# A change to a kernel

A Trainium2 kernel in raw Bass. Each change is traced through the code before it is run; then its result is given, and at the end why.

## The inputs

From the reference program:

~~~python
kernel_name = 'mk_adaln_ffn_d2_seqx_r4_bd91c2'
~~~

The reference program's inputs, by name, type and shape:

~~~text
x: float32 [128, 64, 1024]
cond_128: float32 [128, 128]
fside_S_0: float32 [64]
L0_cond_W0: float32 [128, 128]
L0_cond_b0: float32 [128]
L0_cond_W1: float32 [128, 128]
L0_cond_b1: float32 [128]
L0_cond_W2: float32 [128, 8]
L0_cond_b2: float32 [8]
L0_cond_weight: float32 [8, 64, 64, 1]
L0_cond_bias_k: float32 [8, 64]
L0_ffn_W_base: float32 [1024, 1024]
L0_ffn_b_base: float32 [1024]
L0_ffn_W_gate: float32 [8, 1024]
L0_ffn_W_thr: float32 [1, 1024]
L0_ffn_b_thr: float32 [1]
L0_ffn_A: float32 [8, 16, 1024]
L0_ffn_B: float32 [8, 1024, 16]
L1_cond_weight: float32 [64, 16, 9]
L1_cond_c_weight: float32 [64, 128]
L1_ffn_gate_w: float32 [8, 1024]
L1_ffn_base_w: float32 [1024, 1024]
L1_ffn_base_b: float32 [1024]
L1_ffn_lora_A: float32 [8, 16, 1024]
L1_ffn_lora_B: float32 [8, 1024, 16]
~~~

## The kernel

This version passes the check below. Parts that the changes do not touch are left out, as marked.

~~~python
import concourse.bass as bass
from concourse import mybir
from contextlib import ExitStack
F32 = mybir.dt.float32
F32R = mybir.dt.float32r
U32 = mybir.dt.uint32
ALU = mybir.AluOpType
ACT = mybir.ActivationFunctionType
AX = mybir.AxisListType
P = 128
C = 64
H = 1024
KT = H // P
HB = 512
E_, R_ = 8, 16
ER = E_ * R_
NAG = (ER + E_ + 2, ER + E_)
G, GC = 4, 16
TAPS, REACH = 9, 4
BR = 8
Q = H // BR
EIGHTHS = ((0, 3), (3, 6), (6, 8))
BANK0 = tuple(a * H // BR for a, _ in EIGHTHS)
UP_EIGHTHS = (0, 1, 2, 6, 3, 4, 5, 7)
BANKN = tuple((b - a) * H // BR for a, b in EIGHTHS)
NW = H + NAG[0]
BG = P // GC
HALF_B = BG // 2
SHIFT_ROWS = ((0, 112), (112, P - 1))
SHIFTS = 2 * 16 * len(SHIFT_ROWS)
MODES = 8
MIX_AFTER = (0, 1, 2, 3)
MIX_AFTER_FIRST = (1, 3, 4, 5)
TURN_AFTER, UP_AFTER = 4, 5
PIECES = 4
NC = 4
CH = H // NC
def bcast(ap, axis, n):
    v = ap.unsqueeze(axis)
    shape = list(v.shape)
    shape[axis] = n
    return v.broadcast_to(shape)
def build(nc, x, condw, condr, mixw, l0w, l0b, l0B, convw, l1w, l1b, l1B, out):
    NT = x.shape[0]
    STEPS = NT // P
    x1 = nc.dram_tensor("x1_scratch", [NT, H], F32).ap()
    rows = nc.dram_tensor("row_scratch", [2, STEPS, P], F32).ap()
    atts = nc.dram_tensor("att_scratch", [2, STEPS, MODES], F32).ap()
    with ExitStack() as ctx:
        def sb(name, shape, dt=F32):
            return ctx.enter_context(nc.sbuf_tensor(name, shape, dt))
        def sem(name):
            return ctx.enter_context(nc.semaphore(name))
        stage = sb("stage", [P, KT, NW])
        Whi, Wlo = sb("Whi", [P, KT, NW], F32R), sb("Wlo", [P, KT, NW], F32R)
        Bhi, Blo = sb("Bhi", [P, 2, H], F32R), sb("Blo", [P, 2, H], F32R)
        CT = sb("CT", [P, G, 2, 2, P], F32R)
        shifted = sb("shifted", [P, 2, BR, HALF_B * GC])
        bias = sb("bias", [P, H])
        Xraw = sb("Xraw", [P, 2, H])
        Xhi, Xlo = sb("Xhi", [P, H], F32R), sb("Xlo", [P, H], F32R)
        Y = sb("Y", [P, H])
        Yhi, Ylo = sb("Yhi", [P, 2, H], F32R), sb("Ylo", [P, 2, H], F32R)
        res = sb("res", [P, 2, H])
        outb = sb("outb", [P, 2, H])
# ... lines 66 to 71 left out
        M = sb("M", [P, 2, P], F32R)
# ... lines 73 to 85 left out
        psB = ctx.enter_context(nc.psum_tensor("psB", [P, 6, HB], F32))
        psT = ctx.enter_context(nc.psum_tensor("psT", [P, 2, HB], F32))
        psG, psW = psB[:, 0, :], psB[:, 1, :]
        def turned(par):
            return psB[:, 3 * par + 2, BANKN[2]:BANKN[2] + P]
# ... lines 91 to 108 left out
        b0_in, bias_in = sem("b0_in"), sem("bias_in")
        w_in = [sem(f"w_in{k}") for k in range(KT)]
        l1s_in, conv_zero, conv_in = sem("l1s_in"), sem("conv_zero"), sem("conv_in")
        ident_zero, consts = sem("ident_zero"), sem("consts")
        mm_cond, act_cond, dve_cond = sem("mm_cond"), sem("act_cond"), sem("dve_cond")
        cond_out, att_in = sem("cond_out"), sem("att_in")
        w_hi, w_lo, w_loP = sem("w_hi"), sem("w_lo"), sem("w_loP")
        s_hi, s_lo, s_loP = sem("s_hi"), sem("s_lo"), sem("s_loP")
        base_tile = sem("base_tile")
        x_loaded = [sem(f"x_loaded{p}") for p in range(2)]
        g_loaded = [sem(f"g_loaded{p}") for p in range(2)]
        r_loaded = [sem(f"r_loaded{p}") for p in range(2)]
        row_loaded = [sem(f"row_loaded{p}") for p in range(2)]
        stored = [sem(f"stored{p}") for p in range(2)]
        side_zero, side_out, side_in, y_sum = sem("side_zero"), sem("side_out"), sem("side_in"), sem("y_sum")
        x_hi, x_lo = sem("x_hi"), sem("x_lo")
        prod_ready, agg_ready, m_hi, m_lo = sem("prod_ready"), sem("agg_ready"), sem("m_hi"), sem("m_lo")
        mixed, y_part, y_chunk, yhi_half, ylo_half = sem("mixed"), sem("y_part"), sem("y_chunk"), sem("yhi_half"), sem("ylo_half")
        base_done, ag_copied = sem("base_done"), sem("ag_copied")
        nmax_ready, exp_ready, gate0 = sem("nmax_ready"), sem("exp_ready"), sem("gate0")
        m8_ready, diff_ready, exp2_ready, gate1 = sem("m8_ready"), sem("diff_ready"), sem("exp2_ready"), sem("gate1")
        hw_ready, tr_done, ht_hi, ht_lo = sem("hw_ready"), sem("tr_done"), sem("ht_hi"), sem("ht_lo")
        wts_ready, up_done = sem("wts_ready"), sem("up_done")
        res_ready, rest_added, o_done = sem("res_ready"), sem("rest_added"), sem("o_done")
        def as_f32(ap):
            return ap.bitcast(F32)
        def y_half(ap, layer, h):
            if layer == 0:
                return ap[:, h * HB:(h + 1) * HB]
            return ap.rearrange("p (t n) -> p t n", t=BR)[:, :, h * HALF_B * GC:(h + 1) * HALF_B * GC]
        def run(eng, step):
            def layer(n):
                return n // STEPS if 0 <= n < 2 * STEPS else None
            def peeled(n):
                step(n // 2, n % 2, *(layer(n + d) for d in (-1, 0, 1, 2)))
            for lay in range(2):
                first = lay * STEPS
                peeled(first)
                peeled(first + 1)
                with eng.Fori(first // 2 + 1, (first + STEPS) // 2 - 1) as j:
                    step(j, 0, lay, lay, lay, lay)
                    step(j, 1, lay, lay, lay, lay)
                peeled(first + STEPS - 2)
                peeled(first + STEPS - 1)
        def before(j, par):
            return (j, 0) if par else (j - 1, 1)
        def after(j, par):
            return (j + 1, 0) if par else (j, 1)
        block = ctx.enter_context(nc.Block())
        @block.sync
        def _(sp):
            def load_x(j, par, layer):
                n = 2 * j + par
                if layer == 0:
                    sp.dma_start(Xraw[:, par, 0:H], x[bass.ds(n * P, P), :]).then_inc(x_loaded[par], 16)
                else:
                    dst = Xraw[:, par, :].rearrange("p (b q) -> p b q", b=BG)
                    m = n - STEPS
                    src = x1[bass.ds(m * P, P), :].rearrange("(b i) (r q) -> r i b q", b=BG, r=BR)
                    for r in range(BR):
                        sp.dma_start(dst[r * GC:(r + 1) * GC, :, :], src[r]).then_inc(g_loaded[par], 16)
                sp.dma_start(row[:, par, :], rows[layer, bass.ds(n - layer * STEPS, 1), :].rearrange("a t -> (a t)")
                             .partition_broadcast(P)).then_inc(row_loaded[par], 16)
            sp.dma_start(conds, condw).then_inc(cond_in, 16)
            sp.dma_start(Xraw[:, 0, 0:H], x[0:P, :]).then_inc(x_loaded[0], 16)
            def load_w(ks):
                for k in ks:
                    sp.dma_start(stage[:, k, 0:NW - 1], l0w[k * P:(k + 1) * P, :]).then_inc(w_in[k], 16)
            load_w(range(0, 1))
            sp.wait_ge(dve_cond, 4)
# ... lines 179 to 191 left out
            load_w(range(3, 5))
            sp.dma_start(Xraw[:, 1, 0:H], x[P:2 * P, :]).then_inc(x_loaded[1], 16)
            load_w(range(5, KT))
            sp.dma_start(b0raw, l0B).then_inc(b0_in, 16)
            sp.dma_start(bias[:, :], l0b.partition_broadcast(P)).then_inc(bias_in, 16)
            def step(j, par, lay0, lay, lay1, lay2):
                n = 2 * j + par
                if lay2 is not None:
                    sp.wait_ge(x_hi, n + 1)
                    sp.wait_ge(x_lo, n + 1)
                    if lay == 0:
                        sp.wait_ge(res_ready, n + 1)
                    sp.wait_ge(y_chunk, NC * n + NC)
                    if lay2 == 1:
                        sp.wait_ge(stored[par], 16 * (j - STEPS // 2 + 2))
                    load_x(j + 1, par, lay2)
                if lay == 0 and isinstance(j, int) and n == 0:
                    sp.wait_ge(w_hi, KT)
                    sp.wait_ge(w_lo, KT // 2)
                    sp.wait_ge(w_loP, KT // 2)
                    sp.dma_start(b1raw, l1B).then_inc(l1s_in, 16)
                    sp.wait_ge(conv_zero, 1)
                    for r in range(BR):
                        to = craw[r * GC:(r + 1) * GC, :, :, :].rearrange("p g w (t o) -> p g w t o", o=GC)
                        t0, t1 = max(0, r - REACH), min(BR, r + REACH + 1)
                        u0 = t0 + REACH - r
                        sp.dma_start(to[:, :, 0, t0:t1, :], convw[:, :, u0:u0 + t1 - t0, :]).then_inc(conv_in, 16)
                        if r < REACH:
                            t0, t1, u0 = r + REACH, BR, 0
                        else:
                            t0, t1, u0 = 0, r - REACH + 1, BR + REACH - r
                        sp.dma_start(to[:, :, 1, t0:t1, :], convw[:, :, u0:u0 + t1 - t0, :]).then_inc(conv_in, 16)
                if isinstance(j, int) and n == STEPS - 1:
                    sp.dma_start(bias[:, :], l1b.partition_broadcast(P)).then_inc(bias_in, 16)
                if lay1 == 1:
                    for h in range(2):
                        shift(*after(j, par), h)
                if lay0 is not None:
                    store(*before(j, par), lay0)
                if isinstance(j, int) and n in (1, STEPS - 2):
                    if n > 1:
                        sp.wait_ge(s_hi, 3)
                        sp.wait_ge(s_loP, 2)
                    for k in range(0, KT // 2) if n == 1 else range(KT // 2, KT):
                        sp.dma_start(stage[:, k, 0:H + NAG[1]], l1w.rearrange("(p k) n -> p k n", p=P)[:, k, :])\
                            .then_inc(w_in[k], 16)
                if lay1 == 1:
                    sp.dma_start(res[:, 1 - par, :], x1[bass.ds((n + 1 - STEPS) * P, P), :])\
                        .then_inc(r_loaded[1 - par], 16)
            def shift(j, par, h):
                m = 2 * j + par - STEPS
                sp.wait_ge(side_out, NC * m + 2 * h + 2)
                if isinstance(m, int) and m == 0:
                    sp.wait_ge(side_zero, 1)
                else:
                    sp.wait_ge(y_sum, 2 * m + h - 1)
                for p0, p1 in SHIFT_ROWS:
                    sp.dma_start(shifted[p0 + 1:p1 + 1, h, 0:REACH, :], side[p0:p1, h, 0:REACH, :])\
                        .then_inc(side_in, 16)
                    sp.dma_start(shifted[p0:p1, h, REACH:BR, :], side[p0 + 1:p1 + 1, h, REACH:BR, :])\
                        .then_inc(side_in, 16)
            def store(j, par, layer):
                n = 2 * j + par
                sp.wait_ge(o_done, n + 1)
                to = x1 if layer == 0 else out
                sp.dma_start(to[bass.ds((n - layer * STEPS) * P, P), :], outb[:, par, :]).then_inc(stored[par], 16)
            run(sp, step)
            store(STEPS - 1, 1, 1)
            for par in range(2):
                sp.wait_ge(stored[par], 16 * STEPS)
        @block.gpsimd
        def _(pool):
            pool.memset(ident[:, :], 0.0).then_inc(ident_zero, 1)
            pool.wait_ge(ident_zero, 1)
            pool.affine_select(out=ident[:, :], in_=ident[:, :], compare_op=ALU.not_equal, fill=1.0, base=0,
                               pattern=[[-1, P]], channel_multiplier=1).then_inc(consts, 1)
            for e in range(E_):
                last = pool.memset(iota[:, e:e + 1], float(e))
            last.then_inc(consts, 1)
            pool.memset(as_f32(M[:, :, :]), 0.0)
            pool.memset(stage[:, :, NW - 1:NW], 0.0).then_inc(consts, 1)
            pool.memset(shifted[:, :, :, :], 0.0).then_inc(side_zero, 1)
            def split_lo(k, layer):
                pool.wait_ge(w_hi, KT * layer + k + 1)
                w = H + NAG[layer]
                pool.tensor_tensor(Wlo[:, k, 0:w], stage[:, k, 0:w], as_f32(Whi[:, k, 0:w]), ALU.subtract)\
                    .then_inc(w_loP, 1)
            def low_x(j, par, layer):
                n = 2 * j + par
                w = H // PIECES
                pool.wait_ge(x_hi, n + 1)
                for i in range(PIECES):
                    piece = slice(i * w, (i + 1) * w)
                    last = pool.tensor_tensor(Xlo[:, piece], Xraw[:, par, piece], as_f32(Xhi[:, piece]), ALU.subtract)
                last.then_inc(x_lo, 1)
# ... lines 287 to 313 left out
            residual(0, 0, 0)
            def step(j, par, lay0, lay, lay1, lay2):
                n = 2 * j + par
                if isinstance(j, int) and n == 0:
                    pool.wait_ge(w_hi, KT)
                    pool.wait_ge(w_lo, KT // 2)
                    pool.wait_ge(w_loP, KT // 2)
                    pool.memset(craw, 0.0).then_inc(conv_zero, 1)
                if isinstance(j, int) and n == STEPS - 1:
                    for k in range(1, KT - 2, 2):
                        split_lo(k, 1)
                if lay2 is not None:
                    low_x(j + 1, par, lay2)
                if isinstance(j, int) and n == STEPS - 1:
                    split_lo(KT - 1, 1)
                if lay1 is not None:
                    residual(*after(j, par), lay1)
                if isinstance(j, int) and n == 1:
                    pool.wait_ge(s_hi, 2)
                    pool.tensor_tensor(Blo[:, 1, :], b1raw, as_f32(Bhi[:, 1, :]), ALU.subtract).then_inc(s_loP, 1)
                    pool.wait_ge(s_hi, 3)
                    pool.tensor_tensor(CT[:, :, 1, :, :], craw, as_f32(CT[:, :, 0, :, :]), ALU.subtract)\
                        .then_inc(s_loP, 1)
            run(pool, step)
        @block.scalar
        def _(act):
            act.dma_start(condrs, condr.partition_broadcast(P)).then_inc(condr_in, 16)
            for a in range(2):
                act.dma_start(mixT[a * C:(a + 1) * C, :, :], mixw).then_inc(mix_in, 16)
            def high_x(j, par, layer):
                n = 2 * j + par
                if layer == 0:
                    act.wait_ge(x_loaded[par], 16 * (j + 1))
                else:
                    act.wait_ge(g_loaded[par], 16 * BR * (j - STEPS // 2 + 1))
                if not (isinstance(n, int) and n == 0):
                    act.wait_ge(mixed, NC * n)
                nc.scalar.copy(Xhi[:, :], Xraw[:, par, :]).then_inc(x_hi, 1)
            def high_m(n):
                act.wait_ge(agg_ready, n + 1)
                nc.scalar.copy(M[0:C, 0, 0:C], agg[0:C, :])
                nc.scalar.copy(M[C:P, 0, C:P], agg[C:P, :]).then_inc(m_hi, 1)
            def split_y(j, par, layer, halves):
                n = 2 * j + par
                if 0 in halves and not (isinstance(j, int) and j == 0):
                    act.wait_ge(base_done, n - 1)
                for h in halves:
                    if layer == 0:
                        act.wait_ge(y_chunk, NC * n + 2 * h + 2)
                    else:
                        act.wait_ge(y_sum, 2 * (n - STEPS) + h + 1)
                    nc.scalar.copy(y_half(Yhi[:, par, :], layer, h), y_half(Y[:, :], layer, h)).then_inc(yhi_half, 1)
            def copy_side(j, par, c):
                m = 2 * j + par - STEPS
                act.wait_ge(y_chunk, NC * (m + STEPS) + c + 1)
                if isinstance(m, int) and m == 0:
                    act.wait_ge(agg_ready, STEPS)
                else:
                    act.wait_ge(side_in, SHIFTS * (2 * m + c // 2 - 1))
                bank = psT[:, c % 2, :].rearrange("p (b s t o) -> p b s t o", b=2, s=2, t=BR)
                to = side[:, c // 2, :, :].rearrange("p t (b o) -> p b t o", b=HALF_B)
                b = 2 * (c % 2)
                nc.scalar.copy(to[:, b:b + 2], bank[:, :, 1]).then_inc(side_out, 1)
            def split_w(k, layer):
                act.wait_ge(w_in[k], 16 * (layer + 1))
                if layer:
                    if k < KT - 1:
                        act.wait_ge(base_tile, k + 1)
                    else:
                        act.wait_ge(base_done, STEPS)
                w = H + NAG[layer]
                nc.scalar.copy(Whi[:, k, 0:w], stage[:, k, 0:w]).then_inc(w_hi, 1)
            act.wait_ge(mm_cond, 1)
            nc.scalar.activation(h0, psG[:, 0:P], ACT.Gelu, bias=b0s).then_inc(act_cond, 1)
            act.wait_ge(mm_cond, 3)
            nc.scalar.activation(h1, psW[:, 0:P], ACT.Gelu, bias=b1s).then_inc(act_cond, 1)
            high_x(0, 0, 0)
            act.wait_ge(dve_cond, 2)
            for a in range(2):
                nc.scalar.activation(ex[:, a, :], lg[:, a, :], ACT.Exp, bias=nmx2[:, a:a + 1],
                                     accum_out=sum2[:, a:a + 1]).then_inc(act_cond, 1)
            act.wait_ge(consts, 3)
            for k in range(2):
                split_w(k, 0)
            high_m(0)
            for k in range(2, KT // 2):
                split_w(k, 0)
            split_y(0, 0, 0, range(2))
            high_x(0, 1, 0)
            high_m(1)
            for k in range(KT // 2, KT):
                split_w(k, 0)
            act.wait_ge(b0_in, 16)
            nc.scalar.copy(Bhi[:, 0, :], b0raw).then_inc(s_hi, 1)
            def step(j, par, lay0, lay, lay1, lay2):
                n = 2 * j + par
                last_of_0 = isinstance(j, int) and n == STEPS - 1
                if lay0 is not None:
                    weigh(*before(j, par), lay0)
                for c in range(NC):
                    if last_of_0:
                        split_w(c, 1)
                    if lay1 == 1:
                        copy_side(*after(j, par), c)
                if lay1 is not None:
                    split_y(*after(j, par), lay1, range(0, 1))
                if lay1 == 1 and lay0 is not None:
                    high_ht(*before(j, par))
                if lay2 is not None and not last_of_0:
                    high_x(j + 1, par, lay2)
                if lay1 != 1 and lay0 is not None:
                    high_ht(*before(j, par))
                if lay1 is not None:
                    split_y(*after(j, par), lay1, range(1, 2))
                if lay2 == 0:
                    high_m(n + 2)
                if last_of_0:
                    for k in range(KT // 2, KT - 2):
                        split_w(k, 1)
                    high_x(j + 1, par, lay2)
                if isinstance(j, int) and n == 1:
                    act.wait_ge(l1s_in, 16)
                    nc.scalar.copy(Bhi[:, 1, :], b1raw).then_inc(s_hi, 1)
                    act.wait_ge(conv_in, 16 * 2 * BR)
                    nc.scalar.copy(CT[:, :, 0, :, :], craw).then_inc(s_hi, 1)
                if isinstance(j, int) and n == STEPS - 1:
                    for k in range(KT - 2, KT):
                        split_w(k, 1)
            def weigh(j, par, layer):
                n = 2 * j + par
                if layer == 0:
                    act.wait_ge(nmax_ready, n + 1)
                    nc.scalar.activation(eg, ag[:, ER:ER + E_], ACT.Exp, bias=nmax, accum_out=den[:, 0:1])
                    nc.scalar.activation(texp, ag[:, ER + E_:ER + E_ + 1], ACT.Exp, bias=nbthr, scale=-1.0)\
                        .then_inc(exp_ready, 1)
                else:
                    act.wait_ge(diff_ready, n - STEPS + 1)
                    nc.scalar.activation(e2, diff, ACT.Exp).then_inc(exp2_ready, 1)
            def high_ht(j, par):
                n = 2 * j + par
                act.wait_ge(tr_done, n + 1)
                nc.scalar.copy(HThi[:, :], turned(par)).then_inc(ht_hi, 1)
            run(act, step)
# ... lines 457 to 459 left out
        def _(dve):
            def mixing_matrix(n):
                nc.vector.tensor_tensor(prod, mixT, bcast(attv(n), 2, C), ALU.mult)\
                    .then_inc(prod_ready, 1)
                dve.wait_ge(prod_ready, n + 1)
                if not (isinstance(n, int) and n == 0):
                    dve.wait_ge(m_hi, n)
                nc.vector.tensor_reduce(agg[:, :], prod.rearrange("p k o -> p o k"), AX.X, ALU.add)\
                    .then_inc(agg_ready, 1)
            def low_m(n):
                dve.wait_ge(agg_ready, n + 1)
                dve.wait_ge(m_hi, n + 1)
                nc.vector.tensor_tensor(M[0:C, 1, 0:C], agg[0:C, :], as_f32(M[0:C, 0, 0:C]), ALU.subtract)
                nc.vector.tensor_tensor(M[C:P, 1, C:P], agg[C:P, :], as_f32(M[C:P, 0, C:P]), ALU.subtract)\
                    .then_inc(m_lo, 1)
            def attv(n):
                if isinstance(n, int):
                    return attb[:, n, :]
                return attb[:, bass.ds(n, 1), :].rearrange("p a k -> p (a k)")
            def evacuate_y(j, par, layer, chunks):
                n = 2 * j + par
                if 0 in chunks:
                    dve.wait_ge(row_loaded[par], 16 * (j + 1))
                for c in chunks:
                    h = c // 2
                    dve.wait_ge(mixed, NC * n + c + 1)
                    if not (isinstance(n, int) and n == 0):
                        dve.wait_ge(yhi_half, 2 * n + (h - 1 if layer == 0 else 0))
                    if layer == 0:
                        bank = psT[:, c % 2, :].rearrange("p (b s n) -> p b s n", b=2, s=2)
                        y = Y[:, c * CH:(c + 1) * CH].rearrange("p (b n) -> p b n", b=2)
                        nc.vector.tensor_tensor(y, bank[:, :, 0, :], bcast(row[:, par, :], 1, 2), ALU.add).then_inc(y_part, 1)
                        dve.wait_ge(y_part, NC * n + c + 1)
                        nc.vector.tensor_tensor(y, bank[:, :, 1, :], y, ALU.add).then_inc(y_chunk, 1)
                    else:
                        bank = psT[:, c % 2, :].rearrange("p (b s t o) -> p b s t o", b=2, s=2, t=BR)
                        y = Y[:, :].rearrange("p (t b o) -> p b t o", t=BR, b=BG)[:, 2 * c:2 * c + 2]
                        add = bcast(row[:, par, c * 2 * GC:(c + 1) * 2 * GC].rearrange("p (b o) -> p b o", b=2), 2, BR)
                        nc.vector.tensor_tensor(y, bank[:, :, 0], add, ALU.add).then_inc(y_chunk, 1)
            def add_shifted(j, par, h):
                m = 2 * j + par - STEPS
                dve.wait_ge(side_in, SHIFTS * (2 * m + h + 1))
                dve.wait_ge(y_chunk, NC * (m + STEPS) + 2 * h + 2)
                y = y_half(Y[:, :], 1, h)
                nc.vector.tensor_tensor(y, shifted[:, h, :, :], y, ALU.add).then_inc(y_sum, 1)
            def split_y(j, par, layer, halves):
                n = 2 * j + par
                for h in halves:
                    dve.wait_ge(yhi_half, 2 * n + h + 1)
                    nc.vector.tensor_tensor(y_half(Ylo[:, par, :], layer, h), y_half(Y[:, :], layer, h),
                                            as_f32(y_half(Yhi[:, par, :], layer, h)), ALU.subtract).then_inc(ylo_half, 1)
            def split_w(k, layer):
                dve.wait_ge(w_hi, KT * layer + k + 1)
                w = H + NAG[layer]
                nc.vector.tensor_tensor(Wlo[:, k, 0:w], stage[:, k, 0:w], as_f32(Whi[:, k, 0:w]), ALU.subtract)\
                    .then_inc(w_lo, 1)
            def add_rest(j, par):
                n = 2 * j + par
                r0, r1 = EIGHTHS[2]
                rest = res[:, par, r0 * Q:r1 * Q]
                dve.wait_ge(res_ready, n + 1)
                nc.vector.tensor_tensor(rest, psB[:, 3 * par + 2, 0:BANKN[2]], rest, ALU.add).then_inc(rest_added, 1)
            def emit(j, par, layer):
                n = 2 * j + par
                dve.wait_ge(up_done, n + 1)
                dve.wait_ge(rest_added, n + 1)
                if not (isinstance(j, int) and j == 0):
                    dve.wait_ge(stored[par], 16 * j)
                to = outb[:, par, :].rearrange("p (r q) -> p r q" if layer == 0 else "p (q r) -> p r q", r=BR)
                for b, (r0, r1) in enumerate(EIGHTHS):
                    if b < 2:
                        product = psB[:, 3 * par + b, 0:BANKN[b]].rearrange("p (r q) -> p r q", q=Q)
                    else:
                        product = psB[:, 3 * par:3 * par + 2, BANKN[0]:HB]
                    last = nc.vector.tensor_tensor(
                        to[:, r0:r1, :], product,
                        res[:, par, :].rearrange("p (r q) -> p r q", r=BR)[:, r0:r1, :], ALU.add)
                last.then_inc(o_done, 1)
            dve.wait_ge(condr_in, 16)
# ... lines 539 to 555 left out
            nc.vector.tensor_tensor(crow.rearrange("p (a o) -> p a o", a=2),
                                    psT[0:STEPS, 0, 0:P].rearrange("p (a o) -> p a o", a=2),
                                    bcast(cbs, 1, 2), ALU.add).then_inc(dve_cond, 1)
            nc.vector.tensor_scalar(nbthr, bthrs, -1.0, None, ALU.mult).then_inc(dve_cond, 1)
            dve.wait_ge(att_in, 32)
            dve.wait_ge(mix_in, 32)
# ... lines 562 to 592 left out
            def gates1(j, par, logits):
# ... lines 594 to 601 left out
                dve.wait_ge(exp2_ready, n + 1)
                nc.vector.tensor_scalar(s2, e2, 1.0, None, ALU.add).then_inc(gate1, 1)
                dve.wait_ge(gate1, g + 3)
                nc.vector.reciprocal(r2, s2).then_inc(gate1, 1)
# ... lines 606 to 611 left out
            def weigh(j, par, layer):
                n = 2 * j + par
                w = NAG[layer]
                bank = psB[:, 3 * par + 2, BANKN[2]:BANKN[2] + w]
                dve.wait_ge(base_done, n + 1)
                nc.vector.tensor_copy(ag[:, 0:w], bank).then_inc(ag_copied, 1)
                (gates0 if layer == 0 else gates1)(j, par, bank[:, ER:ER + E_]).then_inc(wts_ready, 1)
                dve.wait_ge(wts_ready, n + 1)
                dve.wait_ge(ag_copied, n + 1)
                if not (isinstance(n, int) and n == 0):
                    dve.wait_ge(tr_done, n)
                nc.vector.tensor_tensor(hw[:, :].rearrange("p (e r) -> p e r", e=E_),
                                        ag[:, 0:ER].rearrange("p (e r) -> p e r", e=E_),
                                        bcast(wts, 2, R_), ALU.mult).then_inc(hw_ready, 1)
            def low_ht(j, par):
                n = 2 * j + par
                dve.wait_ge(ht_hi, n + 1)
                nc.vector.tensor_tensor(HTlo[:, :], turned(par), as_f32(HThi[:, :]), ALU.subtract).then_inc(ht_lo, 1)
            def step(j, par, lay0, lay, lay1, lay2):
                n = 2 * j + par
                last_of_0 = isinstance(j, int) and n == STEPS - 1
                if lay0 is not None:
                    weigh(*before(j, par), lay0)
                if isinstance(j, int) and n == STEPS:
                    split_w(KT - 2, 1)
                if lay1 is not None:
                    evacuate_y(*after(j, par), lay1, range(0, 1))
                if last_of_0:
                    split_w(0, 1)
                if lay1 is not None:
                    evacuate_y(*after(j, par), lay1, range(1, 2))
                if lay2 == 0:
                    mixing_matrix(n + 2)
                if lay1 is not None:
                    evacuate_y(*after(j, par), lay1, range(2, 3))
                if last_of_0:
                    split_w(2, 1)
                if lay1 == 0:
                    split_y(*after(j, par), lay1, range(0, 1))
                if lay1 == 1:
                    add_shifted(*after(j, par), 0)
                if lay1 is not None:
                    evacuate_y(*after(j, par), lay1, range(3, NC))
                if lay1 == 1:
                    split_y(*after(j, par), lay1, range(0, 1))
                if lay0 is not None:
                    low_ht(*before(j, par))
                    add_rest(*before(j, par))
                if lay1 == 0:
                    split_y(*after(j, par), lay1, range(1, 2))
                if lay1 == 1:
                    add_shifted(*after(j, par), 1)
                if lay2 == 0:
                    low_m(n + 2)
                if last_of_0:
                    split_w(4, 1)
                if lay0 is not None:
                    emit(*before(j, par), lay0)
                if lay1 == 1:
                    split_y(*after(j, par), lay1, range(1, 2))
            run(dve, step)
            weigh(STEPS - 1, 1, 1)
            low_ht(STEPS - 1, 1)
            add_rest(STEPS - 1, 1)
            emit(STEPS - 1, 1, 1)
        @block.tensor
        def _(pe):
            mm = nc.tensor.matmul
            def mix(j, par, layer, c):
                n = 2 * j + par
                if c == 0:
                    pe.wait_ge(x_hi, n + 1)
                    pe.wait_ge(x_lo, n + 1)
                    if layer == 0:
                        pe.wait_ge(m_hi, n + 1)
                        pe.wait_ge(m_lo, n + 1)
                    elif isinstance(j, int) and n == STEPS:
                        pe.wait_ge(s_hi, 3)
                        pe.wait_ge(s_loP, 2)
                if layer == 1 and not (isinstance(j, int) and n == STEPS and c < 2):
                    pe.wait_ge(side_out, NC * (n - STEPS) + c - 1)
                elif not (isinstance(n, int) and n == 0 and c < 2):
                    pe.wait_ge(y_chunk, NC * n + c - 1)
                for t in range(2):
                    to = psT[:, c % 2, t * 2 * P:(t + 1) * 2 * P]
                    k = 2 * c + t
                    xs = slice(k * P, (k + 1) * P)
                    if layer == 0:
                        mm(to, Xhi[:, xs], M[:, :, :].rearrange("p s n -> p (s n)"), start=True, stop=False)
                        last = mm(to[:, 0:P], Xlo[:, xs], M[:, 0, :], start=False, stop=True)
                    else:
                        hi, lo = (CT[:, k % G, s, :, :].rearrange("p w n -> p (w n)") for s in range(2))
                        mm(to, Xhi[:, xs], hi, start=True, stop=False)
                        mm(to, Xhi[:, xs], lo, start=False, stop=False)
                        last = mm(to, Xlo[:, xs], hi, start=False, stop=True)
                last.then_inc(mixed, 1)
            def base(j, par, layer, k):
                n = 2 * j + par
                if layer == 0 and k % (KT // 2) == 0:
                    pe.wait_ge(yhi_half, 2 * n + 1 + 2 * k // KT)
                    pe.wait_ge(ylo_half, 2 * n + 1 + 2 * k // KT)
                if layer == 1 and k == 0:
                    pe.wait_ge(yhi_half, 2 * n + 2)
                    pe.wait_ge(ylo_half, 2 * n + 2)
                if k == 0 and not (isinstance(j, int) and j == 0):
                    pe.wait_ge(o_done, n - 1)
                if isinstance(j, int) and n in (0, STEPS):
                    pe.wait_ge(w_hi, KT * layer + k + 1)
                    pe.wait_ge(w_loP if k % 2 else w_lo, KT // 2 * layer + k // 2 + 1)
                yh, yl = Yhi[:, par, k * P:(k + 1) * P], Ylo[:, par, k * P:(k + 1) * P]
                for y, w in ((yh, Whi), (yh, Wlo), (yl, Whi)):
                    for b in range(3):
                        cols = BANKN[b] + (NAG[layer] if b == 2 else 0)
                        last = mm(psB[:, 3 * par + b, 0:cols], y, w[:, k, BANK0[b]:BANK0[b] + cols],
                                  start=(k == 0 and y is yh and w is Whi), stop=(k == KT - 1 and y is yl))
                if isinstance(j, int) and n == STEPS - 1 and k < KT - 1:
                    last.then_inc(base_tile, 1)
                if k == KT - 1:
                    last.then_inc(base_done, 1)
            def turn(j, par):
                n = 2 * j + par
                pe.wait_ge(hw_ready, n + 1)
                if isinstance(n, int) and n == 0:
                    pe.wait_ge(consts, 1)
                mm(turned(par), hw[:, :], ident[:, :], start=True, stop=True, is_transpose=True).then_inc(tr_done, 1)
            def up(j, par, layer):
                n = 2 * j + par
                if isinstance(n, int) and n == 0:
                    pe.wait_ge(s_hi, 1)
                    pe.wait_ge(s_lo, 1)
                pe.wait_ge(ht_hi, n + 1)
                pe.wait_ge(ht_lo, n + 1)
                for y, w in ((HThi, Bhi), (HThi, Blo), (HTlo, Bhi)):
                    for b in range(2):
                        last = mm(psB[:, 3 * par + b, :], y[:, :], w[:, layer, b * HB:(b + 1) * HB],
                                  start=False, stop=(y is HTlo), skip_group_check=True)
                last.then_inc(up_done, 1)
            pe.wait_ge(cond_in, 16)
            mm(psG[:, 0:P], w0s, emb, start=True, stop=True).then_inc(mm_cond, 1)
            for a in range(2):
                last = mm(psT[0:STEPS, 0, a * C:(a + 1) * C], emb[:, a * STEPS:(a + 1) * STEPS], cws,
                          start=True, stop=True)
            last.then_inc(mm_cond, 1)
            pe.wait_ge(act_cond, 1)
            mm(psW[:, 0:P], w1s, h0, start=True, stop=True).then_inc(mm_cond, 1)
            pe.wait_ge(act_cond, 2)
            for a in range(2):
                last = mm(psG[0:STEPS, 128 + a * E_:128 + (a + 1) * E_], h1[:, a * STEPS:(a + 1) * STEPS], w2s,
                          start=True, stop=True)
            last.then_inc(mm_cond, 1)
            pe.wait_ge(dve_cond, 6)
            pe.wait_ge(consts, 3)
            for c in range(NC):
                mix(0, 0, 0, c)
            def step(j, par, lay0, lay, lay1, lay2):
                mix_after = MIX_AFTER_FIRST if isinstance(j, int) and j == 0 and par == 0 else MIX_AFTER
                for k in range(KT):
                    base(j, par, lay, k)
                    if k == TURN_AFTER and lay0 is not None:
                        turn(*before(j, par))
                    if k in mix_after and lay1 is not None:
                        mix(*after(j, par), lay1, mix_after.index(k))
                    if k == UP_AFTER and lay0 is not None:
                        up(*before(j, par), lay0)
            run(pe, step)
            turn(STEPS - 1, 1)
            up(STEPS - 1, 1, 1)
_OUT = ((128, 64, 1024), "float32")
def kernel(**inputs):
    import numpy as np
    import concourse.bacc as bacc
    from concourse.bass_utils import run_bass_kernel_spmd
    a = {k: np.asarray(v) for k, v in inputs.items()}
    def rq(w):
        return w.reshape(*w.shape[:-1], Q, BR).swapaxes(-1, -2).reshape(w.shape)
    def up(w):
        return rq(w).reshape(ER, BR, Q)[:, UP_EIGHTHS, :].reshape(ER, H)
# ... lines 789 to 807 left out
    for name, v in arrays.items():
        v = np.ascontiguousarray(v)
        feeds[f"in_{name}"] = v
        args.append(nc.dram_tensor(f"in_{name}", v.shape, mybir.dt.from_np(v.dtype), kind="ExternalInput").ap())
    out = nc.dram_tensor("out", (a["x"].shape[0] * C, H), F32, kind="ExternalOutput").ap()
# ... lines 813 to 816 left out
~~~

## The check

Each version is built for the chip and then run in the instruction-level simulator with its race detector on. The run must end, and the outputs must be finite and agree with the reference within bounds. A version can fail by a data race, a semaphore race, a deadlock, NaN or inf, wrong values, a read of memory that it has not written, or a refusal by the build. The simulator fills memory that was never written with NaN and refuses most reads of bytes that still belong to an earlier tile.

## Change 1, to the kernel above

~~~diff
--- before.py
+++ after.py
@@ -28,10 +28,12 @@
 HALF_B = BG // 2
 SHIFT_ROWS = ((0, 112), (112, P - 1))
 SHIFTS = 2 * 16 * len(SHIFT_ROWS)
+STORE0 = 16 * (1 + BG)
 MODES = 8
 MIX_AFTER = (0, 1, 2, 3)
+CONV_AFTER = (0, 0, 1, 1)
 MIX_AFTER_FIRST = (1, 3, 4, 5)
-TURN_AFTER, UP_AFTER = 4, 5
+TURN_AFTER, UP_AFTER = (4, 2), (5, 3)
 PIECES = 4
 NC = 4
 CH = H // NC
@@ -43,7 +45,9 @@
 def build(nc, x, condw, condr, mixw, l0w, l0b, l0B, convw, l1w, l1b, l1B, out):
     NT = x.shape[0]
     STEPS = NT // P
+    STORED0 = STORE0 * (STEPS // 2)
     x1 = nc.dram_tensor("x1_scratch", [NT, H], F32).ap()
+    x1b = nc.dram_tensor("x1_block_scratch", [NT, H], F32).ap()
     rows = nc.dram_tensor("row_scratch", [2, STEPS, P], F32).ap()
     atts = nc.dram_tensor("att_scratch", [2, STEPS, MODES], F32).ap()
     with ExitStack() as ctx:
@@ -162,11 +166,7 @@
                 if layer == 0:
                     sp.dma_start(Xraw[:, par, 0:H], x[bass.ds(n * P, P), :]).then_inc(x_loaded[par], 16)
                 else:
-                    dst = Xraw[:, par, :].rearrange("p (b q) -> p b q", b=BG)
-                    m = n - STEPS
-                    src = x1[bass.ds(m * P, P), :].rearrange("(b i) (r q) -> r i b q", b=BG, r=BR)
-                    for r in range(BR):
-                        sp.dma_start(dst[r * GC:(r + 1) * GC, :, :], src[r]).then_inc(g_loaded[par], 16)
+                    sp.dma_start(Xraw[:, par, :], x1b[bass.ds((n - STEPS) * P, P), :]).then_inc(g_loaded[par], 16)
                 sp.dma_start(row[:, par, :], rows[layer, bass.ds(n - layer * STEPS, 1), :].rearrange("a t -> (a t)")
                              .partition_broadcast(P)).then_inc(row_loaded[par], 16)
             sp.dma_start(conds, condw).then_inc(cond_in, 16)
@@ -203,7 +203,7 @@
                         sp.wait_ge(res_ready, n + 1)
                     sp.wait_ge(y_chunk, NC * n + NC)
                     if lay2 == 1:
-                        sp.wait_ge(stored[par], 16 * (j - STEPS // 2 + 2))
+                        sp.wait_ge(stored[par], STORE0 * (j - STEPS // 2 + 2))
                     load_x(j + 1, par, lay2)
                 if lay == 0 and isinstance(j, int) and n == 0:
                     sp.wait_ge(w_hi, KT)
@@ -255,10 +255,15 @@
                 sp.wait_ge(o_done, n + 1)
                 to = x1 if layer == 0 else out
                 sp.dma_start(to[bass.ds((n - layer * STEPS) * P, P), :], outb[:, par, :]).then_inc(stored[par], 16)
+                if layer == 0:
+                    blocks = x1b[bass.ds(n * P, P), :].rearrange("(r i) (b q) -> b i r q", r=BR, b=BG)
+                    for b in range(BG):
+                        sp.dma_start(blocks[b], outb[b * GC:(b + 1) * GC, par, :].rearrange("p (r q) -> p r q", r=BR))\
+                            .then_inc(stored[par], 16)
             run(sp, step)
             store(STEPS - 1, 1, 1)
             for par in range(2):
-                sp.wait_ge(stored[par], 16 * STEPS)
+                sp.wait_ge(stored[par], STORED0 + 16 * (STEPS // 2))
         @block.gpsimd
         def _(pool):
             pool.memset(ident[:, :], 0.0).then_inc(ident_zero, 1)
@@ -345,7 +350,7 @@
                 if layer == 0:
                     act.wait_ge(x_loaded[par], 16 * (j + 1))
                 else:
-                    act.wait_ge(g_loaded[par], 16 * BR * (j - STEPS // 2 + 1))
+                    act.wait_ge(g_loaded[par], 16 * (j - STEPS // 2 + 1))
                 if not (isinstance(n, int) and n == 0):
                     act.wait_ge(mixed, NC * n)
                 nc.scalar.copy(Xhi[:, :], Xraw[:, par, :]).then_inc(x_hi, 1)
@@ -410,18 +415,23 @@
                 last_of_0 = isinstance(j, int) and n == STEPS - 1
                 if lay0 is not None:
                     weigh(*before(j, par), lay0)
-                for c in range(NC):
-                    if last_of_0:
-                        split_w(c, 1)
-                    if lay1 == 1:
+                if lay1 == 1:
+                    for c in range(NC):
                         copy_side(*after(j, par), c)
+                        if last_of_0 and c == 1:
+                            split_w(0, 1)
+                if last_of_0:
+                    for k in range(1, KT // 2):
+                        split_w(k, 1)
+                if lay1 == 1 and not last_of_0:
+                    high_ht(*before(j, par))
+                    if lay2 is not None:
+                        high_x(j + 1, par, lay2)
                 if lay1 is not None:
                     split_y(*after(j, par), lay1, range(0, 1))
-                if lay1 == 1 and lay0 is not None:
-                    high_ht(*before(j, par))
-                if lay2 is not None and not last_of_0:
+                if lay1 == 0 and lay2 is not None:
                     high_x(j + 1, par, lay2)
-                if lay1 != 1 and lay0 is not None:
+                if (lay1 != 1 or last_of_0) and lay0 is not None:
                     high_ht(*before(j, par))
                 if lay1 is not None:
                     split_y(*after(j, par), lay1, range(1, 2))
@@ -524,7 +534,7 @@
                 dve.wait_ge(up_done, n + 1)
                 dve.wait_ge(rest_added, n + 1)
                 if not (isinstance(j, int) and j == 0):
-                    dve.wait_ge(stored[par], 16 * j)
+                    dve.wait_ge(stored[par], STORE0 * j if layer == 0 else STORED0 + 16 * (j - STEPS // 2))
                 to = outb[:, par, :].rearrange("p (r q) -> p r q" if layer == 0 else "p (q r) -> p r q", r=BR)
                 for b, (r0, r1) in enumerate(EIGHTHS):
                     if b < 2:
@@ -634,41 +644,47 @@
                     weigh(*before(j, par), lay0)
                 if isinstance(j, int) and n == STEPS:
                     split_w(KT - 2, 1)
-                if lay1 is not None:
-                    evacuate_y(*after(j, par), lay1, range(0, 1))
-                if last_of_0:
+                if lay1 == 0:
+                    evacuate_y(*after(j, par), 0, range(0, 2))
+                    if lay2 == 0:
+                        mixing_matrix(n + 2)
+                    evacuate_y(*after(j, par), 0, range(2, 3))
+                    split_y(*after(j, par), 0, range(0, 1))
+                    evacuate_y(*after(j, par), 0, range(3, NC))
+                    if lay0 is not None:
+                        low_ht(*before(j, par))
+                        add_rest(*before(j, par))
+                    split_y(*after(j, par), 0, range(1, 2))
+                    if lay2 == 0:
+                        low_m(n + 2)
+                    if lay0 is not None:
+                        emit(*before(j, par), lay0)
+                elif last_of_0:
+                    evacuate_y(*after(j, par), 1, range(0, 2))
                     split_w(0, 1)
-                if lay1 is not None:
-                    evacuate_y(*after(j, par), lay1, range(1, 2))
-                if lay2 == 0:
-                    mixing_matrix(n + 2)
-                if lay1 is not None:
-                    evacuate_y(*after(j, par), lay1, range(2, 3))
-                if last_of_0:
+                    evacuate_y(*after(j, par), 1, range(2, NC))
                     split_w(2, 1)
-                if lay1 == 0:
-                    split_y(*after(j, par), lay1, range(0, 1))
-                if lay1 == 1:
                     add_shifted(*after(j, par), 0)
-                if lay1 is not None:
-                    evacuate_y(*after(j, par), lay1, range(3, NC))
-                if lay1 == 1:
-                    split_y(*after(j, par), lay1, range(0, 1))
-                if lay0 is not None:
+                    split_y(*after(j, par), 1, range(0, 1))
                     low_ht(*before(j, par))
                     add_rest(*before(j, par))
-                if lay1 == 0:
-                    split_y(*after(j, par), lay1, range(1, 2))
-                if lay1 == 1:
                     add_shifted(*after(j, par), 1)
-                if lay2 == 0:
-                    low_m(n + 2)
-                if last_of_0:
+                    split_y(*after(j, par), 1, range(1, 2))
                     split_w(4, 1)
-                if lay0 is not None:
                     emit(*before(j, par), lay0)
-                if lay1 == 1:
-                    split_y(*after(j, par), lay1, range(1, 2))
+                elif lay1 == 1:
+                    evacuate_y(*after(j, par), 1, range(NC))
+                    low_ht(*before(j, par))
+                    add_rest(*before(j, par))
+                    add_shifted(*after(j, par), 0)
+                    emit(*before(j, par), lay0)
+                    split_y(*after(j, par), 1, range(0, 1))
+                    add_shifted(*after(j, par), 1)
+                    split_y(*after(j, par), 1, range(1, 2))
+                else:
+                    low_ht(*before(j, par))
+                    add_rest(*before(j, par))
+                    emit(*before(j, par), lay0)
             run(dve, step)
             weigh(STEPS - 1, 1, 1)
             low_ht(STEPS - 1, 1)
@@ -712,7 +728,6 @@
                     pe.wait_ge(ylo_half, 2 * n + 1 + 2 * k // KT)
                 if layer == 1 and k == 0:
                     pe.wait_ge(yhi_half, 2 * n + 2)
-                    pe.wait_ge(ylo_half, 2 * n + 2)
                 if k == 0 and not (isinstance(j, int) and j == 0):
                     pe.wait_ge(o_done, n - 1)
                 if isinstance(j, int) and n in (0, STEPS):
@@ -720,6 +735,8 @@
                     pe.wait_ge(w_loP if k % 2 else w_lo, KT // 2 * layer + k // 2 + 1)
                 yh, yl = Yhi[:, par, k * P:(k + 1) * P], Ylo[:, par, k * P:(k + 1) * P]
                 for y, w in ((yh, Whi), (yh, Wlo), (yl, Whi)):
+                    if layer == 1 and k == 0 and y is yl:
+                        pe.wait_ge(ylo_half, 2 * n + 2)
                     for b in range(3):
                         cols = BANKN[b] + (NAG[layer] if b == 2 else 0)
                         last = mm(psB[:, 3 * par + b, 0:cols], y, w[:, k, BANK0[b]:BANK0[b] + cols],
@@ -764,14 +781,16 @@
             for c in range(NC):
                 mix(0, 0, 0, c)
             def step(j, par, lay0, lay, lay1, lay2):
-                mix_after = MIX_AFTER_FIRST if isinstance(j, int) and j == 0 and par == 0 else MIX_AFTER
+                first = isinstance(j, int) and j == 0 and par == 0
+                mix_after = MIX_AFTER_FIRST if first else CONV_AFTER if lay1 == 1 else MIX_AFTER
                 for k in range(KT):
                     base(j, par, lay, k)
-                    if k == TURN_AFTER and lay0 is not None:
+                    if k == TURN_AFTER[lay] and lay0 is not None:
                         turn(*before(j, par))
-                    if k in mix_after and lay1 is not None:
-                        mix(*after(j, par), lay1, mix_after.index(k))
-                    if k == UP_AFTER and lay0 is not None:
+                    for c in range(NC):
+                        if k == mix_after[c] and lay1 is not None:
+                            mix(*after(j, par), lay1, c)
+                    if k == UP_AFTER[lay] and lay0 is not None:
                         up(*before(j, par), lay0)
             run(pe, step)
             turn(STEPS - 1, 1)
~~~

### Trace

1. The hunks in order.
 - Constants: `STORE0 = 16 * (1 + BG)` = 144, `CONV_AFTER`, and per-layer pairs for `TURN_AFTER` and `UP_AFTER`.
 - `build`: `STORED0`, and a new DRAM scratch `x1b`.
 - sync `load_x`: eight gathers from `x1` become one load from `x1b`.
 - sync `step`: the `stored` wait is scaled by `STORE0`.
 - `store`: eight more DMAs into `x1b` in layer 0, and a new final wait.
 - scalar `high_x`: `g_loaded` counted by 16.
 - scalar `step`: new order of `copy_side`, `split_w`, `high_ht`, `high_x`, `split_y`.
 - vector `emit`: rescaled `stored` wait.
 - vector `step`: new order.
 - tensor `base`: the `ylo_half` wait moves before the `yl` matmuls.
 - tensor `step`: new positions of mix, turn and up.
 - gates0, gates1, kernel and residual are partly left out, and those lines are not guessed at.

2. Numbers. The output has 128*64 = 8192 rows, so STEPS = 64 and tiles 0..63 are layer 0, 64..127 layer 1. STORED0 = 144*32 = 4608 per parity. The final value is 4608 + 16*32 = 5120, equal to the last wait.

3. Does `x1b` hold what the gathers delivered? The store writes row r*16+i, column b*128+q, from `outb[b*16+i, r*128+q]`. The old load put x1 row b*16+i, column r*128+q, into Xraw partition r*16+i, column b*128+q. The mapping is identical. Both sides of each DMA are [16, 8, 128], and the SBUF side steps partitions in dim 0 only, as the Trainium skill's DMA page demands. Layer 0 `emit` lays outb out as "p (r q)", which fits.

4. Can 144 counts arrive as a mix of two tiles? The Trainium skill's DMA page says DMAs in flight on one semaphore can fill each other's counts. `emit` for layer 0 waits `STORE0 * j` before writing outb, and `store` waits `o_done`, so tile 2j+par issues its nine DMAs only after every earlier tile of that parity has counted fully. Tile 2: 144. Tile 62 (j=31): 4464. Tile 64 (j=32): 4608 + 0. Tile 126: 4608 + 16*31. The nine DMAs of a tile are awaited only as a whole, so no mix is possible. The outb overwrite is covered by the same waits.

5. Is `x1b` read before it is written? At n=62 (j=31, lay2=1) sync waits `stored[0]` >= 144, then loads tile 0's rows. At n=125 it waits 144*32 = 4608, tile 63, whose store is issued at step 64. The residual load of `x1` at step n for tile n+1 follows the wait made at step n-1 on the same queue: at n=63, step 62 awaited tile 0. One load per parity is in flight, since the next waits `x_hi`; `g_loaded` >= 16*(j-31) is 16 for tile 64 and 512 for tile 126. This closes.

6. Middle layer 1 step n, m = n+1-64: is there a cycle?
 - PE: base k=0, mix(n+1) c=0,1, base k=1, mix c=2,3, base k=2, turn(n-1), base k=3, up(n-1), rest.
 - mix c=2 waits side_out 4m+1, the first `copy_side`; c=3 waits 4m+2.
 - ACT issues weigh(n-1), then copies c=0..3, each waiting only for `y_chunk` and the earlier tile's `side_in`.
 - DVE issues weigh(n-1), then evacuates all four chunks, matching.
 - ACT high_ht(n-1) waits for turn after k=2; base k=1,2 need nothing from step n.
 - high_x(n+2) waits mixed 4(n+2), met after k=1, and the load issued first by sync in step n.
 - DVE low_ht gives `ht_lo`, up follows, then `emit` gets `up_done`.
 - add_shifted(0) waits side_in from sync's shift, queued before store(n-1). shift h=1 waits side_out 4m+4 and y_sum 2m, both before `emit`.
 - store(n-1) then receives `o_done`.
 - ACT split_y waits y_sum, which no later ACT instruction feeds.
 No cycle appears.

7. Step 63, the transition. mix(64) c=0,1 wait y_chunk 255 and 256; c=2 waits side_out 1.
 - ACT copies c=0,1, then split_w(0,1) needs base_tile 1, given by base k=0.
 - DVE evacuates chunks 0,1 and does split_w(0,1) on w_hi 9, then chunks 2,3.
 - ACT copies 2,3 and splits 1..3 on base_tile 2..4; DVE split_w(2,1) needs w_hi 11.
 - add_shifted(64,0) and ACT split_y half 0 follow. high_ht(62) waits turn after k=4, since lay=0. DVE low_ht(62), add_rest, add_shifted 1 and split_y half 1 follow.
 - split_w(4,1) needs w_hi 13, given by ACT after split_y half 1.
 - `emit`(62) needs up after k=5.
 - Pool's splits 1,3,5 need w_hi 10, 12, 14, all before ACT high_x(65); low_x follows, then w_hi 16 from base_done 64.
 All finish, and w_hi still counts k in order.

8. Step 64: base(64,6) waits w_lo 8; DVE does weigh(63), then split_w(6) on w_hi 15, posted at the end of ACT step 63. turn(63) after k=2 depends on weigh(63) only. `emit(63)` takes lay0 = 0. Steps 126 and 127: lay2 is None, so no high_x; with lay1 None, ACT calls high_ht through `lay1 != 1` and DVE takes the `else`. Layer 0 orders are unchanged on ACT, DVE and PE; step 0 keeps `MIX_AFTER_FIRST`.

9. PSUM banks. The Trainium skill's PSUM page makes any two engines on one bank and quadrant collide.
 - psT bank c%2: DVE read, then ACT after `y_chunk`, then PE after `side_out`.
 - Bank 3*par+2: PE turn, ACT high_ht on `tr_done`, DVE low_ht on `ht_hi`, add_rest behind it on the strict-FIFO VectorE queue. Banks 3*par and +1: up, then `emit` on `up_done`.
 - base of the next same-parity tile waits `o_done`, and up(n-1) touches the other parity from base(n).
 No pair is left open.

10. Does moving the `ylo_half` wait expose a read? The first six matmuls of k=0 read Yhi, Whi, Wlo; the wait precedes the first `yl`, and mix comes later still. Ylo's overwrite follows `yhi_half`, whose ACT copy waits `base_done` n-1 of the tile that read that parity.

11. High_x and high_ht run earlier: Xhi waits `mixed`, and low_x follows `x_hi`. HThi's previous reader, up(n-2), precedes turn(n-1) on PE, and the TensorE page states matmuls complete in program order. In layer 1, Y is overwritten only after yhi_half 2n and DVE's own earlier split_y.

12. Weighing: every count matches, every wait has an earlier source, and every new operand is legal. The riskiest new access is the single load from `x1b`, closed by `sp.wait_ge(stored[par], STORE0 * (j - STEPS // 2 + 2))` together with `emit`'s wait. A pass is forecast, with remaining doubt in the unseen lines.

Verdict before the run: it passes the check (chance of passing: 90 in 100).

### Result

The version failed with a semaphore race.

~~~text
SemaphoreRace: DVE (I-1692) waits for semaphore $142 side_in >= 64, which can be met by SP (I-307) (incremented it to 16), SP (I-308) (incremented it to 32), SP (I-309) (incremented it to 48), SP (I-310) (incremented it to 64) and also by SP (I-313) (incremented it to 80), SP (I-314) (incremented it to 96), SP (I-315) (incremented it to 112), SP (I-316) (incremented it to 128): on hardware the wait may pass after either.
~~~

## Trying a fix

DVE I-1692 is the `add_shifted` wait for `side_in` >= 64: m=0, h=0. SP I-307 to I-310 are that half's four DMAs; I-313 to I-316 are half 1's, reaching 128. Both halves share `side_in`. Before the change, chunk 3 was evacuated after `add_shifted` 0, so `side_out` 4m+4, hence shift h=1, followed it. The change's `evacuate_y(*after(j, par), 1, range(2, NC))` before `add_shifted` at `last_of_0`, and `range(NC)` in the middle branch, removed that order; `y_sum` 2m names only the previous tile. `copy_side`'s wait for `SHIFTS * (2m - 1)` also counts one half on `side_in`. A repair must order half 1's increments after half 0's counted ones. Making `shift` h=1 wait `y_sum` 2m+1 does so for both readers and keeps the new evacuation order.

~~~diff
--- before.py
+++ after.py
@@ -244,6 +244,6 @@
                 if isinstance(m, int) and m == 0:
                     sp.wait_ge(side_zero, 1)
-                else:
-                    sp.wait_ge(y_sum, 2 * m + h - 1)
+                if not (isinstance(m, int) and m == 0 and h == 0):
+                    sp.wait_ge(y_sum, 2 * m + 2 * h - 1)
                 for p0, p1 in SHIFT_ROWS:
                     sp.dma_start(shifted[p0 + 1:p1 + 1, h, 0:REACH, :], side[p0:p1, h, 0:REACH, :])\
~~~

Half 0 still waits `y_sum` 2m-1; half 1 now waits 2m+1, also at m=0, so its DMAs follow DVE's wait for half 0. The risk is a cycle through the sync queue. `add_shifted` 0 needs `low_ht`, `add_rest` and half 0's DMAs, none behind the new wait, and `store` of the earlier tile still precedes nothing those need. Counts stay as they were. A second fault hidden by this one, perhaps in left-out lines, is the main doubt. Chance of passing: 88 in 100.

The patched version passed the check.

The run confirms that the fault is gone and no other stops the check; the patched version was not run on a chip. The patch orders the halves for both readers. Only the vector wait could have passed early on data: before `copy_side` of tile m, ACT's own `split_y` of the tile before has waited for `y_sum` 2m, and `add_shifted` posts that only after its wait for all of that tile's `side_in` counts. It gives up half 1's DMAs beside `low_ht`, `add_rest` and `add_shifted` 0. "A repair must order half 1's increments after half 0's counted ones" is too strong: a semaphore for each half would need no such order. No other printed place needs mending.

## Why change 1 failed

The deciding rule is the one that step 4 cites: two DMAs in flight on one semaphore can fill each other's count. Unless the waiting engine already knows the count reached, a wait for at least a count of DMA increments is safe only if each increment it did not count is ordered after the wait or after the increments it counted.

Before the change the vector queue supplied that order, from `add_shifted(..., 0)` through chunk 3's `y_chunk` and `copy_side` c=3 to `side_out` 4m+4. The change took that order away, so a chip could add half-landed `shifted` rows; not run there.

The trace in hindsight. Step 4 asked the right question, "Can 144 counts arrive as a mix of two tiles?", but only of `stored`. No step asked it of `side_in`, whose DMA and wait lines are unchanged. Step 6 visited the exact place, "shift h=1 waits side_out 4m+4 and y_sum 2m, both before `emit`", and tested it only for a cycle. Step 7 likewise listed the evacuation of chunks 2 and 3 ahead of add_shifted and drew nothing from it. Step 12's "every count matches" did not settle which DMAs fill a count.

Following the moved chunk 3 evacuation through `y_chunk`, `copy_side`, `side_out` 4 and `shift` would have shown it before the run: nothing on that path any longer includes the wait for 64. The patched version puts `y_sum` 2m+1 there.

To carry over. When a change reorders waits and posts on one engine, check every semaphore shared by several DMA batches: unless the waiting engine already knows the earlier batch landed, the later batch's issue must still be ordered after the wait for the earlier batch, or after that batch's counted increments, even where the DMA and wait lines themselves are untouched.
